# A change to a kernel

A Trainium2 kernel in raw Bass. Each change is traced through the code before it is run; then its result is given, and at the end why.

## The inputs

The reference program's inputs, by name, type and shape:

~~~text
x: float32 [6250, 128]
src: int32 [106250]
dst: int32 [106250]
edge_attr_64: float32 [106250, 64]
L0_gnn_W1: float32 [3, 128, 256]
L0_gnn_b1: float32 [3, 256]
L0_gnn_gamma: float32 [3, 256]
L0_gnn_beta: float32 [3, 256]
L0_gnn_W2: float32 [3, 256, 128]
L0_gnn_b2: float32 [3, 128]
L1_gnn_nw0: float32 [64, 128]
L1_gnn_ew0: float32 [64, 64]
L1_gnn_fnw0: float32 [128, 128]
L1_gnn_fnb0: float32 [128]
L1_gnn_few0: float32 [128, 128]
L1_gnn_feb0: float32 [128]
L1_gnn_g0: float32 [128]
L1_gnn_b0: float32 [128]
L1_gnn_nw1: float32 [64, 128]
L1_gnn_ew1: float32 [64, 128]
L1_gnn_fnw1: float32 [128, 128]
L1_gnn_fnb1: float32 [128]
L1_gnn_few1: float32 [128, 128]
L1_gnn_feb1: float32 [128]
L1_gnn_g1: float32 [128]
L1_gnn_b1: float32 [128]
L1_gnn_nw2: float32 [64, 128]
L1_gnn_ew2: float32 [64, 128]
L1_gnn_fnw2: float32 [128, 128]
L1_gnn_fnb2: float32 [128]
L1_gnn_few2: float32 [128, 128]
L1_gnn_feb2: float32 [128]
L1_gnn_g2: float32 [128]
L1_gnn_b2: float32 [128]
~~~

## The kernel

This version passes the check below. Parts that the changes do not touch are left out, as marked.

~~~python
from contextlib import ExitStack
import concourse.bass as bass
from concourse import mybir
F32, I32, BF16 = mybir.dt.float32, mybir.dt.int32, mybir.dt.bfloat16
ALU = mybir.AluOpType
ACT = mybir.ActivationFunctionType
AX = mybir.AxisListType.X
N, E, D, DE, HID, HALF = 6250, 106250, 128, 64, 256, 64
ROW = D + HALF
L = 3
P = 128
TILE = 125
SPLIT = TILE // 16 * 16
CH = 250
NCH = N // CH
J = 4
GE = P * J
NG = -(-E // GE)
LAST = E - (NG - 1) * GE
W = P // 3
NP = N + W
GT = NG // 2
RING = 8
# ... lines 24 to 29 stand in the diff
        self.base, self.off = base, off
    def __sub__(self, lag):
        return At(self.base, self.off - lag)
    def inside(self, n):
        return self.base is not None or 0 <= self.off < n
    def times(self, m, c=0):
        return self.off * m + c if self.base is None else self.base * m + (self.off * m + c)
def pipeline(e, n, unroll, peel, tail, body):
    end = peel + (n - peel - 1) // unroll * unroll
    for i in range(peel):
        body(At(None, i))
    with e.Fori(peel, end, unroll) as base:
        base = e.bass.s_assert_within(base, peel, end - unroll,
                                      skip_runtime_bounds_check_because="the loop counts by its step")
        for u in range(unroll):
            body(At(base, u))
    for i in range(end, n + tail):
        body(At(None, i))
def wait(e, sem, i, m=1, c=None):
    v = i.times(m, m if c is None else c)
    if not isinstance(v, int) or v > 0:
        e.wait_ge(sem, v)
def gnn_kernel(nc, a, out):
    with ExitStack() as ctx:
        def sb(name, shape, dt=F32):
            return ctx.enter_context(nc.sbuf_tensor(name, shape, dt))
# ... lines 56 to 67 left out
        acc = sb("acc", [P, 2, NP])
        hid = acc
# ... lines 70 to 80 left out
        onehot = sb("onehot", [P, RING, J, P])
# ... lines 82 to 90 left out
        shifts = sb("shifts", [1, NG], I32)
# ... lines 92 to 95 left out
        row_i, row_f = ([slot[0:GT, 2 * t + h, 0:GE] for h in range(2)] for t in (1, 2))
        relw = [slot[0:GT, 6, h * GE // 2:(h + 1) * GE // 2].bitcast(BF16) for h in range(2)]
        ident = sb("ident", [P, P])
        iota_w = sb("iota_w", [P, W])
# ... lines 100 to 106 stand in the diff
        sh = sb("sh", [P, 2 * NCH])
        cmax = sb("cmax", [P, NCH])
        small = sb("small", [P, 16])
        row = sb("row", [1, 2, NG])
        xmax = sb("xmax", [P, 2 * NCH])
        negc = sb("negc", [P, 1])
        flag = sb("flag", [1, 1], I32)
        params = sb("params", [P, 7 + 2 * HID])
        b1, gam, bet, b2 = params[:, 0:2], params[:, 2:4], params[:, 4:6], params[:, 6:7]
        W1 = params[:, 7:7 + HID]
        W2 = params[:, 7 + HID:7 + 2 * HID].rearrange("p (h m) -> p h m", h=2)
        vecs = sb("vecs", [P, 4 * L])
        ps = [ctx.enter_context(nc.psum_tensor(f"ps{i}", [P, 512], F32)) for i in range(8)]
        def cols(i):
            return bass.ds(i.times(CH), CH) if not isinstance(i.times(CH), int) else slice(i.off * CH, (i.off + 1) * CH)
# ... lines 122 to 128 left out
        def pair(k, width=CH):
# ... lines 130 to 143 left out
        def setup_pool(e, S):
            e.memset(ident[:, :], 1.0).then_inc(S("const"), 1)
            e.wait_ge(S("const"), 1)
            e.affine_select(out=ident[:, :], in_=ident[:, :], compare_op=ALU.is_equal, fill=0.0, base=0,
                            pattern=[[-1, P]], channel_multiplier=1).then_inc(S("const"), 1)
            e.iota(iota_w[:, :], pattern=[[1, W]], base=0, channel_multiplier=0,
                   allow_small_or_imprecise_dtypes=True).then_inc(S("const"), 1)
# ... lines 151 to 156 stand in the diff
            e.wait_ge(S("zeros"), 3)
        def setup_dve(e, S):
            def then(ins):
                ins.then_inc(S("v"), 1)
# ... lines 161 to 167 stand in the diff
            then(e.tensor_tensor(iota_p[:, :], iota_t[:, 0:1], iota_t[:, 3:4], ALU.add))
            e.wait_ge(S("indices"), 16 * 4)
            for h in range(2):
                e.tensor_copy(row_f[h], row_i[h].bitcast(I32)).then_inc(S("row_f"), 1)
            e.tensor_copy(rel[:, :, :], dst_i).then_inc(S("rel"), 1)
            then(e.tensor_copy(start_f, start_i))
            e.wait_ge(S("row_f"), 2)
            for h in range(2):
                then(e.tensor_copy(small[0:GT, h:h + 1], row_f[h][:, 0:1]))
                e.tensor_scalar(relw[h], row_f[h], small[0:GT, h:h + 1], None, ALU.subtract).then_inc(S("relw"), 1)
            e.wait_ge(S("rel"), 1)
            then(e.tensor_tensor(rel[:, :, :], rel[:, :, :],
                                 start_f.rearrange("p (g o) -> p g o", o=1).broadcast_to([P, NG, J]), ALU.subtract))
            flat = rel[:, :, :].rearrange("p g j -> p (g j)")
            then(e.tensor_reduce(small[:, 2:3], flat, AX, ALU.max))
            then(e.tensor_reduce(small[:, 3:4], flat, AX, ALU.min))
            then(e.tensor_scalar(small[:, 3:4], small[:, 3:4], -float(W), None, ALU.mult))
            then(e.tensor_reduce(small[:, 8:9], small[:, 2:4], AX, ALU.max))
            e.sem_inc(S("worst"), 1)
            e.wait_ge(S("starts"), 16)
# ... lines 188 to 197 stand in the diff
                g = vecs[:, 4 * l + 2:4 * l + 3]
                then(e.tensor_scalar(g, g, (1.0 + EPS) ** -0.5, None, ALU.mult))
        def shift_pe(e, S):
            e.wait_ge(S("max_col"), 1)
            e.transpose(ps[2][0:1, 0:P], small[:, 11:12], ident[:, :]).then_inc(S("max_row"), 1)
            e.wait_ge(S("max_one"), 1)
            e.matmul(ps[3][:, 0:1], ones[:, :], small[0:1, 12:13], start=True, stop=True).then_inc(S("max_all"), 1)
        def shift_dve(e, S):
            e.tensor_reduce(small[:, 11:12], cmax[:, :], AX, ALU.max).then_inc(S("max_col"), 1)
            shift_rest(e, S)
        def shift_rest(e, S):
            e.wait_ge(S("max_row"), 1)
            e.tensor_reduce(small[0:1, 12:13], ps[2][0:1, 0:P], AX, ALU.max).then_inc(S("max_one"), 1)
            e.wait_ge(S("max_all"), 1)
            e.tensor_scalar(negc[:, :], ps[3][:, 0:1], -1.0, None, ALU.mult).then_inc(S("shift"), 1)
            e.tensor_scalar(small[0:1, 10:11], small[0:1, 12:13], RANGE, small[0:1, 10:11], ALU.is_gt, ALU.max).then_inc(S("shift"), 1)
            e.wait_ge(S("shift"), 2)
            e.tensor_copy(flag[0:1, 0:1], small[0:1, 10:11]).then_inc(S("shift"), 1)
        SHIFT = "max_col max_row max_one max_all shift".split()
        def row_stats(e, S, rows, i, t=None):
# ... lines 218 to 224 left out
            def then(ins):
                v[0] += 1
                ins.then_inc(S("scale"), 1)
                e.wait_ge(S("scale"), v[0])
# ... lines 229 to 259 left out
        def setup_phase():
            TILES = 2 * NCH
            PART = TILES // 5
# ... lines 263 to 290 left out
            def dve(e, S):
                for k in range(5):
                    at = slice(k * PART, (k + 1) * PART)
                    e.wait_ge(S(f"x{k}"), 32)
# ... lines 295 to 302 stand in the diff
                e.tensor_tensor(xmax[0:TILE, :], xmax[0:TILE, :], sc[0:TILE, :], ALU.mult).then_inc(S("xmax"), 1)
                e.wait_ge(S("xmax"), 6)
                e.tensor_tensor(xmax[0:TILE, :], xmax[0:TILE, :], sh[0:TILE, :], ALU.add).then_inc(S("xmax"), 1)
                e.wait_ge(S("xmax"), 7)
# ... lines 307 to 312 stand in the diff
                    e.wait_ge(S("turn"), i + 1)
                    e.tensor_copy(in_order(xT[:, i * STEP * TILE:i * STEP * TILE + n]), by_node(ps[4 + i % 4][:, 0:n])).then_inc(S("xT"), 1)
            def act(e, S):
                for k in range(5):
                    at = slice(k * PART, (k + 1) * PART)
                    by_sixteens(e, x_rows[:, at, :], a["x"][:, k * PART * D:(k + 1) * PART * D].rearrange("p (t d) -> p t d", d=D), S(f"x{k}"))
                row_roots(e, S)
                for i in range(STEPS):
                    if i >= 4:
                        e.wait_ge(S("turn"), i - 3)
                        e.wait_ge(S(TABLE[i % 4]), 32 * (i // 4))
                    for k, t in enumerate(tiles(i)):
                        ins = e.activation(hrow[i % 4][:, k, :], x_rows[:, t, :], ACT.Relu, bias=sh[0:TILE, t:t + 1],
# ... lines 326 to 336 stand in the diff
                    for k in range(len(tiles(i))):
                        ins = e.transpose(ps[4 + i % 4][:, k * TILE:(k + 1) * TILE], hrow[i % 4][:, k, :], ident[0:TILE, 0:TILE])
                    ins.then_inc(S("turn"), 1)
            names = ("zeros indices starts src weights vecs row_f rel relw rel_out const worst worst_row v x0 x1 x2 x3 x4 xmax "
                     "stats var root scale norm h turn xT").split() + TABLE + SHIFT
# ... lines 342 to 344 left out
        def node_general(who, e, S):
            if who == "dve":
                def step(i):
                    q = acc[:, 0, cols(i)]
                    e.reciprocal(q, acc[:, 0, cols(i)]).then_inc(S("quot"), 1)
                    wait(e, S("quot"), i, 3, 1)
                    e.tensor_tensor(q, q, acc[:, 1, cols(i)], ALU.mult).then_inc(S("quot"), 1)
                    wait(e, S("quot"), i, 3, 2)
                    e.tensor_tensor(q, q, xT[:, cols(i)], ALU.add).then_inc(S("quot"), 1)
# ... lines 354 to 358 left out
        def relay(sweeps):
            def part(who, e, S):
                before = 1
                if who == "dve":
                    e.sem_inc(S("baton"), 1)
                for turns in sweeps:
                    def lap(g):
                        for k, (owner, step) in enumerate(turns):
                            if owner == who:
                                e.wait_ge(S("baton"), g.times(len(turns), k + before))
                                begin(e, S)
                                step(e, S, g)
                                begin(e, S)
                                e.drain()
                                e.sem_inc(S("baton"), 1)
                    with e.Fori(0, NG - 1, 1) as base:
                        lap(At(base, 0))
                    lap(At(None, NG - 1))
                    before += len(turns) * NG
                e.wait_ge(S("baton"), before)
                e.drain()
# ... lines 380 to 382 left out
        def bias(l, k):
# ... lines 384 to 392 left out
        def all_gather(name, jobs):
            def step(e, S, g):
# ... lines 395 to 400 left out
                e.wait_ge(S("gather_all_" + name), g.times(m, m))
# ... lines 402 to 404 left out
        def take_destinations(name):
            def step(e, S, g):
                e.dma_start(drow[:, :], a["dst_pad"][one(g), :]).then_inc(S(name), 16)
                e.wait_ge(S(name), g.times(16, 16))
            return step
        def turn_rows(bank, rows, width=P):
# ... lines 411 to 414 left out
        def few0_of(e, bank, t, e0T):
            to = bank[:, :].rearrange("p (h t a q) -> p t h a q", h=2, t=2, a=2)[:, t, :, :, :]
            return e.matmul(to, few0_e[t][:, :], e0T.rearrange("p (h a) q -> p h a q", a=2), start=True, stop=True)
        def edges_general(attr, term):
            m, ex_m, exps = work[:, 0, :], work[:, 1:3, :], work[:, 1, :]
            eaT = work[:, 3, 0:2 * P]
            e0T = work[0:HALF, 5, :]
            er = ring[:, 1, :, 2 * D:2 * D + HALF]
            term_out = spare[:, 0, :]
# ... lines 424 to 437 left out
            def load_attr(e, S, g):
                e.dma_start(eaT, a["edge_attr"][one(g), :, :].rearrange("o p q -> (o p) q")).then_inc(S("all_ea"), 16)
                e.wait_ge(S("all_ea"), g.times(16, 16))
# ... lines 441 to 449 left out
            def few_e0(e, S, g):
# ... lines 451 to 454 left out
            def store_term(e, S, g):
                e.dma_start(e0_few[one(g), :, :].rearrange("o p q -> (o p) q"), term_out).then_inc(S("all_term"), 16)
                e.wait_ge(S("all_term"), g.times(16, 16))
# ... lines 458 to 475 left out
            def part(who, e, S):
                if who == "dve":
                    e.memset(greatest, 0.0)
                    e.memset(acc[:, 0, :], TINY)
                    e.memset(acc[:, 1, :], 0.0)
                    e.drain()
                passes(who, e, S)
                node_general(who, e, S)
            return part
        def edge_layers_general():
            X, A, T = work[:, 0, :], work[:, 1, :], work[:, 2, :]
            own, other = ring[:, 0, :, :], ring[:, 1, :, 0:ROW]
            dst_f = small[:, 0:J]
            def load_dst(e, S, g):
                e.dma_start(dst_cols[:, 0:J].rearrange("p (o j) -> p o j", o=1),
                            a["dst_pad"][one(g), :].rearrange("o (p j) -> p o j", j=J)).then_inc(S("all_cols"), 16)
                e.wait_ge(S("all_cols"), g.times(16, 16))
# ... lines 493 to 498 left out
            def load_term(e, S, g):
                e.dma_start(X, e0_few[one(g), :, :].rearrange("o p q -> (o p) q")).then_inc(S("all_term"), 16)
                e.wait_ge(S("all_term"), g.times(16, 16))
# ... lines 502 to 539 left out
        def gathers(e, S, i, table, dst, tag):
            s = i.off % RING
            wait(e, S("idx"), i)
# ... lines 543 to 549 left out
        def first_indices(e, S):
            for g in range(RING):
                e.activation(idx_ring[:, g, :], src_idx[:, g, :], ACT.Copy).then_inc(S("idx"), 1)
        def next_indices(e, S, i):
            if i.base is not None or i.off + RING < NG:
                e.activation(idx_ring[:, i.off % RING, :].rearrange("p (o j) -> p o j", o=1),
                             src_idx[:, bass.ds(i.times(1, RING), 1), :], ACT.Copy).then_inc(S("idx"), 1)
        def make_onehot(e, i, onehot=onehot):
            g = bass.ds(i.times(1), 1)
            to = rel[:, g, :].rearrange("p o j -> p (o j)").rearrange("p (j o) -> p j o", o=1).broadcast_to([P, J, W])
            at = iota_w[:, :].rearrange("p (o w) -> p o w", o=1).broadcast_to([P, J, W])
            return e.tensor_tensor(onehot[:, i.off % RING, :, 0:W], to, at, ALU.is_equal)
        def window_start(e, i):
            return e.value_load(starts[0:1, bass.ds(i.times(1), 1)], min_val=0, max_val=N - 1)
# ... lines 564 to 575 stand in the diff
            def attributes_used(e, S, k):
                if attr:
                    wait(e, S("e0"), k)
                else:
                    wait(e, S("sums"), k)
            def sync(e, S):
                e.dma_start(params[:, :], a["params"][layer, :, :]).then_inc(S("params"), 16)
                if both:
                    def step(i):
                        if i.inside(NG):
                            attributes_used(e, S, i - 4)
                            begin(e, S)
                            at = slice(i.off, i.off + 1) if i.base is None else bass.ds(i.times(1), 1)
                            e.dma_start(eaT[i.off % 4], a["edge_attr"][at, :, :].rearrange("o p q -> (o p) q")
                                        ).then_inc(S(f"ea{i.off % 4}"), 16)
                        if term and (i - 6).inside(NG):
                            k = i - 6
                            wait(e, S("term"), k)
                            begin(e, S)
                            dst = e0_few[bass.ds(k.times(1), 1), :, :].rearrange("o p q -> (o p) q")
                            e.dma_start(dst, term_out[k.off % 4]).then_inc(S(f"term_out{k.off % 4}"), 16)
                    pipeline(e, NG, RING, RING, 6, step)
                    if term:
                        for s in range(4):
                            e.wait_ge(S(f"term_out{s}"), 16 * (NG // 4))
                e.wait_ge(S("params"), 16)
            def pool(e, S):
                def step(i):
                    summed(e, S, i - RING)
                    gathers(e, S, i, msg_table, msg, layer)
                pipeline(e, NG, RING, RING, 0, step)
            def act(e, S):
                first_indices(e, S)
                e.activation(acc[:, 0, 0:N], xT, ACT.Copy).then_inc(S("kept"), 1)
                def step(i):
                    if i.inside(NG):
                        gathered(e, S, i, layer)
# ... lines 613 to 624 stand in the diff
                    if attr:
                        for h in range(J // 2):
                            ins = e.matmul(bank[:, c0 + h * P:c0 + (h + 1) * P], eaT[k.off % 4][:, h * P:(h + 1) * P],
                                           ew0_pair[:, :], start=True, stop=True)
                        return ins
                    return e.matmul(bank[:, c0:c0 + 2 * P], ew0_pair[:, :], eaT[k.off % 4], start=True, stop=True)
                def node_sums(k, bank):
                    s = k.off % RING
                    wait(e, S("mexp"), k)
                    wait(e, S("onehot"), k)
                    for n, rows in enumerate((ex, msg)):
                        for j in range(J):
                            ins = e.matmul(bank[:, n * P:(n + 1) * P], rows[:, s, j, :], onehot[:, s, j, :],
                                           start=(j == 0), stop=(j == J - 1))
                    return ins
                def step(i):
                    if not both and i.inside(NG):
# ... lines 642 to 651 stand in the diff
                        node_sums(k, bank)
                        wait(e, S("er"), k)
                        for j in range(J):
                            ins = e.matmul(bank[0:HALF, 2 * P:3 * P], er[k.off % RING][:, j, :], onehot[:, k.off % RING, j, :],
                                           start=(j == 0), stop=(j == J - 1))
                        ins.then_inc(S("sums"), 1)
# ... lines 658 to 666 stand in the diff
                        wait(e, S("e0T"), i - banks)
                        wait(e, S("acc"), i - lead - banks)
                        if i.inside(NG):
                            ins = attributes(i, bank, 2 * P)
# ... lines 671 to 677 stand in the diff
                    e.memset(t[:, 1, :], 0.0).then_inc(S("zero"), 1)
                e.wait_ge(S("zero"), 8)
                def onehot_of(i):
                    summed(e, S, i - RING)
                    make_onehot(e, i).then_inc(S("onehot"), 1)
# ... lines 683 to 689 stand in the diff
                        onehot_of(i)
                        if attr:
                            e0_by_edge(i)
                    if i.inside(NG):
                        s = i.off % RING
                        wait(e, S("exp"), i)
                        e.scalar_tensor_tensor(out=msg[:, s, :, :], in0=msg[:, s, :, :], scalar=EPS_MSG,
                                               in1=ex[:, s, :, :], op0=ALU.add, op1=ALU.mult).then_inc(S("mexp"), 1)
                    if (i - late).inside(NG):
# ... lines 699 to 701 left out
                        wait(e, S("acc"), k - 1)
                        new = ps[(k.off + lead) % banks][:, 0:2 * P].rearrange("p (k w) -> p k w", k=2)[:, :, 0:W]
                        e.tensor_tensor(sums[k.off % 4][:, :, 0:W], sums[(k.off - 1) % 4][:, :, bass.ds(by, W)], new,
                                        ALU.add).then_inc(S("acc"), 1)
                        if attr:
# ... lines 707 to 709 left out
                            e.tensor_tensor(place, place, ps[k.off % banks][0:HALF, 2 * P:2 * P + W], ALU.add).then_inc(S("agg0"), 1)
                    if term and i.inside(NG):
                        wait(e, S("sums"), i)
                        wait(e, S("few_e0"), i - RING)
                        e.tensor_scalar(er[i.off % RING], ps[i.off % banks][:, 2 * P:4 * P].rearrange("p (j c) -> p j c", j=J), 0.0,
                                        None, ALU.max).then_inc(S("e0T"), 1)
# ... lines 716 to 719 left out
                    if (i - late).inside(NG):
                        k = i - late
                        wait(e, S("acc"), k)
                        e.reciprocal(aggr[k.off % 4], sums[k.off % 4][:, 0, 0:W]).then_inc(S("over"), 1)
                    if (i - late - 1).inside(NG):
# ... lines 725 to 727 left out
                        wait(e, S("acc"), k)
                        e.tensor_tensor(t, t, sums[k.off % 4][:, 1, 0:W], ALU.mult).then_inc(S("quot"), 1)
                    if (i - late - 2).inside(NG):
                        k = i - late - 2
                        w = window_start(e, k)
                        if k.base is None and k.off == 0:
                            e.wait_ge(S("kept"), 1)
                        wait(e, S("quot"), k)
# ... lines 736 to 744 stand in the diff
                e.wait_ge(S("params"), 16)
            general = general_part(edges_general(attr, term))
# ... lines 747 to 753 stand in the diff
            def pool(e, S):
                if last:
                    return
                def step(i):
                    wait(e, S("x_new"), i)
                    begin(e, S)
# ... lines 760 to 782 stand in the diff
                e.wait_ge(S("root"), 1)
                then(e.reciprocal(sc[:, 0:2], sc[:, 0:2]))
                then(e.tensor_tensor(sc[:, 0:2], sc[:, 0:2], gam[:, :], ALU.mult))
                then(e.tensor_tensor(sh[:, 0:2], mean, sc[:, 0:2], ALU.mult))
                then(e.tensor_tensor(sh[:, 0:2], bet[:, :], sh[:, 0:2], ALU.subtract))
                e.sem_inc(S("norm"), 1)
                def out_rows(i):
                    if i.inside(NCH):
# ... lines 791 to 796 left out
                        e.tensor_scalar(b, ps[i.off % 4][:, 0:CH], b2[:, :], 0.0, ALU.add, ALU.max).then_inc(S("x_new"), 1)
# ... lines 798 to 803 left out
                    if last and (i - 2).inside(NCH):
                        k = i - 2
                        at = slice(2 * k.off, 2 * k.off + 2) if k.base is None else bass.ds(k.times(2), 2)
# ... lines 807 to 814 left out
                    if not last and (i - 1).inside(NCH):
                        k = i - 1
                        wait(e, S("x_new"), k)
                        c = slice(k.off, k.off + 1) if k.base is None else bass.ds(k.times(1), 1)
                        e.tensor_reduce(cmax[:, c], xc[k.off % 4], AX, ALU.max).then_inc(S("cmax"), 1)
                if last:
                    e.wait_ge(S("x_in"), 32)
                pipeline(e, NCH, 4, 8, 3 if last else 2, out_rows)
                if not last:
# ... lines 824 to 836 stand in the diff
                def out_rows(i):
                    if i.inside(NCH):
                        wait(e, S("W2"), i - 4)
                        for h in range(2):
                            ins = e.activation(hr[i.off % 4][:, h, :], hid[:, h, cols(i)], ACT.Relu,
                                               bias=sh[:, h:h + 1], scale=sc[:, h:h + 1])
# ... lines 843 to 855 stand in the diff
                        wait(e, S("x_new"), i - 4)
                        for h in range(2):
                            ins = e.matmul(ps[i.off % 4][:, 0:CH], W2[:, h, :], hr[i.off % 4][:, h, :],
# ... lines 859 to 871 left out
            def sync(e, S):
# ... lines 873 to 886 left out
                    by_sixteens(e, rows_of(msg_table, i), hrow[i.off % 4], S(TABLE[i.off % 4]))
                pipeline(e, NCH, 4, 4, 0, step)
                stores(e, S, TABLE, NCH)
# ... lines 890 to 896 stand in the diff
            nrow = [ring[0:TILE, 4 + b, 2, 0:2 * D].rearrange("p (k d) -> p k d", k=2) for b in range(4)]
            hrow = [ring[0:TILE, 4 + b, 0:2, 0:ROW] for b in range(4)]
            xc = [work[:, 0, b * 256:b * 256 + CH] for b in range(2)]
            x1 = [work[:, 1 + b // 2, b % 2 * 256:b % 2 * 256 + CH] for b in range(4)]
            parts = [slot[0:TILE, b, 0:3 * ROW].bitcast(BF16).rearrange("p (k q d) -> p k q d", k=2, q=3) for b in range(4)]
            rest = [spare[0:TILE, b, 0:2 * ROW].rearrange("p (k d) -> p k d", k=2) for b in range(2)]
            zero = spare[0:W, 2, 0:3 * ROW // 2].bitcast(BF16)
            def pe(e, S):
                def step(i):
# ... lines 906 to 913 left out
                    if (i - 2).inside(NCH):
# ... lines 915 to 917 left out
                        e.matmul(ps[2 + k.off % 2][:, 0:CH], lin["nw0"][:, :], xc[k.off % 2], start=True, stop=True).then_inc(S("nw0"), 1)
                    if (i - 3).inside(NCH):
# ... lines 920 to 922 left out
                        e.matmul(ps[4][:, 0:CH], lin["fnw0"][:, :], Z0[:, cols(k)], start=True, stop=True).then_inc(S("fnw0"), 1)
                    if (i - 5).inside(NCH):
# ... lines 925 to 927 left out
                        e.matmul(ps[5][:, 0:CH], nw1_pair[:, :], x1[k.off % 4], start=True, stop=True).then_inc(S("nw1"), 1)
# ... lines 929 to 938 left out
            def act(e, S):
                row_roots(e, S)
                def step(i):
# ... lines 942 to 944 left out
                    if (i - 2).inside(NCH):
                        k = i - 2
                        wait(e, S("nw0"), k)
                        e.activation(Z0[HALF:P, cols(k)], ps[2 + k.off % 2][HALF:P, 0:CH], ACT.Relu).then_inc(S("h0"), 1)
                    if (i - 3).inside(NCH):
# ... lines 950 to 952 left out
                        e.activation(x1[k.off % 4], ps[4][:, 0:CH], ACT.Relu, bias=bias(0, 0)).then_inc(S("y"), 1)
                    if (i - 5).inside(NCH):
                        k = i - 5
                        wait(e, S("nw1"), k)
                        e.activation(Z1[HALF:P, cols(k)], ps[5][HALF:P, 0:CH], ACT.Relu).then_inc(S("h1"), 1)
                pipeline(e, NCH, 4, 8, 5, step)
            def dve(e, S):
                e.memset(zero, 0.0).then_inc(S("zero"), 1)
                row_scales(e, S)
                def step(i):
                    if (i - 1).inside(NCH):
# ... lines 964 to 966 left out
                        e.tensor_copy(in_order(xc[k.off % 2]), by_node(ps[k.off % 2][:, 0:CH])).then_inc(S("xc"), 1)
                    if (i - 4).inside(NCH):
                        k = i - 4
                        wait(e, S("y"), k)
                        e.tensor_scalar(x1[k.off % 4], x1[k.off % 4], bias(0, 2), bias(0, 3), ALU.mult, ALU.add).then_inc(S("x1"), 1)
                    if (i - 6).inside(NCH):
# ... lines 973 to 985 left out
                        e.tensor_tensor(rest[b % 2], hrow[b], parts[b][:, :, 0, :], ALU.subtract).then_inc(S("high"), 1)
                pipeline(e, NCH, 4, 12, 6, step)
            def pool(e, S):
                def step(i):
                    b = i.off % 4
                    begin(e, S)
                    e.memset(Z1[0:HALF, cols(i)], 0.0).then_inc(S("z"), 1)
                    e.memset(Z2[:, cols(i)], 0.0).then_inc(S("z"), 1)
# ... lines 994 to 999 left out
                    e.tensor_tensor(parts[b][:, :, 2, :], rest[b % 2], parts[b][:, :, 1, :], ALU.subtract).then_inc(S("low"), 1)
                for i in range(NCH):
                    step(At(None, i))
                e.memset(Z1[0:HALF, N:NP], 0.0).then_inc(S("z"), 1)
                e.memset(Z2[:, N:NP], 0.0).then_inc(S("z"), 1)
                e.wait_ge(S("z"), 2 * NCH + 2)
            def sync(e, S):
                e.wait_ge(S("zero"), 1)
                e.dma_start(h_parts[N:NP, :, :].rearrange("r k d -> r (k d)"), zero).then_inc(S("zeros"), 16)
# ... lines 1009 to 1026 left out
        def edge_layers_phase():
# ... lines 1028 to 1030 left out
            left = xT_all[:, RING * GE:(RING + 1) * GE].rearrange("p (j c) -> p j c", j=J)
# ... lines 1032 to 1035 left out
            def sync(e, S):
                def step(i):
                    if i.inside(NG):
# ... lines 1039 to 1043 left out
                        at = bass.ds(i.times(1), 1)
# ... lines 1045 to 1047 left out
                        for q in range(3):
                            e.dma_start(window[q * W:(q + 1) * W, s, :], h_parts[bass.ds(w, W), q, :]).then_inc(S(f"window{s}"), 16)
                        e.dma_start(X1[s], e0_few[at, :, :].rearrange("o p q -> (o p) q")).then_inc(S(f"term{s}"), 16)
# ... lines 1051 to 1063 left out
            def pe(e, S):
                def step(i):
# ... lines 1066 to 1080 left out
                    if (i - 2).inside(NG):
# ... lines 1082 to 1084 left out
                        turn(e, S, k, ps[3 + k.off % 2], D, HALF, D).then_inc(S("turn2"), 1)
# ... lines 1086 to 1098 left out
                    if (i - 7).inside(NG):
# ... lines 1100 to 1103 left out
                        wait(e, S("onehot"), k)
# ... lines 1105 to 1110 left out
            def act(e, S):
                first_indices(e, S)
                def by_edge(k, bank, c0, name):
                    return e.activation(ring[:, k.off % RING, :, c0:c0 + HALF],
                                        bank[:, :].rearrange("p (j c) -> p j c", j=J)[:, :, 0:HALF], ACT.Relu).then_inc(S(name), 1)
                def step(i):
                    if i.inside(NG):
# ... lines 1118 to 1121 left out
                        e.activation(A[i.off % 2], X1[i.off % RING], ACT.Relu, bias=bias(0, 1)).then_inc(S("A"), 1)
# ... lines 1123 to 1125 left out
                    if (i - 6).inside(NG):
                        k = i - 6
                        wait(e, S("left"), k)
                        e.activation(parts[k.off % 2][1], left, ACT.Copy).then_inc(S("mid"), 1)
                    if (i - 5).inside(NG):
# ... lines 1131 to 1133 left out
                        e.activation(parts[k.off % 2][0], ring[:, k.off % RING, :, ROW:ROW + D], ACT.Copy).then_inc(S("high"), 1)
                    if (i - 3).inside(NG):
# ... lines 1136 to 1138 left out
                        e.activation(C[k.off % 2], ps[5][:, :], ACT.Relu, bias=bias(1, 1)).then_inc(S("C"), 1)
# ... lines 1140 to 1143 left out
            def dve(e, S):
# ... lines 1145 to 1149 left out
                def step(i):
# ... lines 1151 to 1154 left out
                    if i.inside(NG):
                        s = i.off % RING
                        wait(e, S("turn1"), i)
                        wait(e, S(f"term{s}"), i, 2, 16 - 2 * s)
# ... lines 1159 to 1164 left out
                    if (i - 8).inside(NG):
# ... lines 1166 to 1169 left out
                        for half, Z in ((slice(0, HALF), Z1), (slice(HALF, P), Z2)):
                            place = Z[half, bass.ds(w, W)]
                            e.tensor_tensor(place, place, ps[7][half, 0:W], ALU.add).then_inc(S("agg"), 1)
                    if (i - 4).inside(NG):
                        k = i - 4
                        wait(e, S("sums"), k - RING)
                        make_onehot(e, k, onehot_b).then_inc(S("onehot"), 1)
                    if (i - 6).inside(NG):
                        k = i - 6
                        wait(e, S("mid"), k)
                        e.tensor_tensor(parts[k.off % 2][2], left, parts[k.off % 2][1], ALU.subtract).then_inc(S("low"), 1)
                    if (i - 5).inside(NG):
# ... lines 1182 to 1184 left out
                        e.tensor_tensor(left, ring[:, k.off % RING, :, ROW:ROW + D], parts[k.off % 2][0],
                                        ALU.subtract).then_inc(S("left"), 1)
# ... lines 1187 to 1192 left out
        def output_phase():
# ... lines 1194 to 1198 left out
            def pe(e, S):
                def step(i):
                    if i.inside(NCH):
                        wait(e, S("y"), i - 2)
                        e.matmul(ps[i.off % 2][:, 0:CH], lin["fnw1"][:, :], Z1[:, cols(i)], start=True, stop=True).then_inc(S("fnw1"), 1)
                    if (i - 1).inside(NCH):
# ... lines 1205 to 1207 left out
                        e.matmul(ps[2 + k.off % 2][0:HALF, 0:CH], lin["nw2"][:, 0:HALF], y[k.off % 2], start=True, stop=True).then_inc(S("nw2"), 1)
# ... lines 1209 to 1272 left out
        for made in ((hidden_phase(),) * 2, edge_layers_phase(), (output_phase(),) * 2):
# ... lines 1274 to 1280 left out
            def S(name):
                if name.startswith("gather"):
                    if name not in gather_sems:
                        gather_sems[name] = sem(name)
                    return gather_sems[name]
                return shared[turn][used.index(name)]
            return S
        block = ctx.enter_context(nc.Block())
        def program(e, who):
# ... lines 1290 to 1297 left out
            def run(list_of_phases):
                for name, used, parts in list_of_phases:
                    if who == "sync" and done:
                        last, turn = done[-1]
# ... lines 1302 to 1329 left out
def laid_out(x, np):
# ... lines 1331 to 1353 left out
    return dict(
# ... lines 1355 to 1360 left out
        params=np.concatenate([halves(x["L0_gnn_b1"]), halves(x["L0_gnn_gamma"]), halves(x["L0_gnn_beta"]),
# ... lines 1362 to 1377 left out
~~~

## The check

Each version is built for the chip and then run in the instruction-level simulator with its race detector on. The run must end, and the outputs must be finite and agree with the reference within bounds. A version can fail by a data race, a semaphore race, a deadlock, NaN or inf, wrong values, a read of memory that it has not written, or a refusal by the build. The simulator fills memory that was never written with NaN and refuses most reads of bytes that still belong to an earlier tile. The race detector takes semaphore waits and drains, with what follows from them, as order. Queue order serves between TensorE's matmuls and transposes, except in the row-tile case below; on another engine it does not order a compute instruction's write after an earlier compute instruction's read, whatever the distance. It also counts as data races, when nothing orders them, two engines on one PSUM bank and 32-partition quadrant, reads included; two matmuls from different row tiles of one tiling mode into one bank and quadrant; and two Pool instructions in which different Q7 cores both read or both write the same 16 partitions, the cores being counted from each operand's start partition. A wait on an engine's compute instruction covers its earlier compute instructions. Most reads of SBUF or PSUM bytes last written under another tensor's name are refused, padding included.

## Change 1, to the kernel above

~~~diff
--- before.py
+++ after.py
@@ -24,6 +24,11 @@
 EPS_MSG, EPS = 1e-7, 1e-5
 TINY = 1e-37
 RANGE = 60.0
+HC = 31 * RING
+BEHIND = 3 * RING
+DONE = RING + 9
+NHC = (NG - BEHIND) // RING
+REST = (N - NHC * HC) // 3
 MATS = ["nw0", "few1", "fnw0", "fnw1", "fnw2", "nw2", "nw1", "ew0", "ew1", "ew2", "few0_e0", "few0_e1", "few0_h"]
 class At:
     def __init__(self, base, off):
@@ -100,7 +105,9 @@
         iota_p = sb("iota_p", [P, 1])
         iota_t = sb("iota_t", [P, 4])
         ones = sb("ones", [1, P])
-        stat = sb("stat", [P, 2, NCH, 6])
+        stat = sb("stat", [P, 2, (NHC + 3) * RING])
+        stat6 = sb("stat6", [P, 2, NHC + 3, 6])
+        ends = sb("ends", [1, NHC])
         mv = sb("mv", [P, 3, 2 * NCH])
         rstat = slot[0:TILE, 7, 0:2 * NCH * 6].rearrange("p (t s) -> p t s", s=6)
         sc = sb("sc", [P, 2 * NCH])
@@ -151,6 +158,8 @@
             e.iota(iota_t[:, 0:1], pattern=[[0, 1]], base=0, channel_multiplier=1,
                    allow_small_or_imprecise_dtypes=True).then_inc(S("const"), 1)
             e.memset(ones[:, :], 1.0).then_inc(S("const"), 1)
+            e.iota(ends[:, :], pattern=[[HC, NHC]], base=HC, channel_multiplier=0,
+                   allow_small_or_imprecise_dtypes=True).then_inc(S("const"), 1)
             e.memset(xT_all[:, N:NP], 0.0).then_inc(S("zeros"), 1)
             e.memset(Z0[:, :], 0.0).then_inc(S("zeros"), 1)
             e.memset(onehot[:, :, :, :], 0.0).then_inc(S("zeros"), 1)
@@ -161,7 +170,7 @@
                 then.n += 1
                 e.wait_ge(S("v"), then.n)
             then.n = 0
-            e.wait_ge(S("const"), 5)
+            e.wait_ge(S("const"), 6)
             then(e.tensor_scalar(iota_t[:, 1:2], iota_t[:, 0:1], float(W), -float(W), ALU.is_ge, ALU.mult))
             then(e.tensor_scalar(iota_t[:, 2:3], iota_t[:, 0:1], 2.0 * W, -float(W), ALU.is_ge, ALU.mult))
             then(e.tensor_tensor(iota_t[:, 3:4], iota_t[:, 1:2], iota_t[:, 2:3], ALU.add))
@@ -188,10 +197,16 @@
             then(e.tensor_copy(row[:, 0, :], starts[:, :]))
             then(e.memset(row[:, 1, :], 0.0))
             then(e.tensor_tensor(row[:, 1, 1:NG], row[:, 0, 1:NG], row[:, 0, 0:NG - 1], ALU.subtract))
+            then(e.tensor_reduce(small[0:1, 13:14], row[:, 1, :], AX, ALU.min))
+            then(e.tensor_scalar(small[0:1, 13:14], small[0:1, 13:14], -float(W), None, ALU.mult))
+            then(e.tensor_tensor(ends[:, :], ends[:, :], row[:, 0, DONE + 1:DONE + 1 + NHC * RING:RING], ALU.subtract))
+            then(e.tensor_reduce(small[0:1, 14:15], ends[:, :], AX, ALU.max))
+            then(e.tensor_scalar(small[0:1, 14:15], small[0:1, 14:15], float(W), None, ALU.mult))
             then(e.tensor_scalar(row[:, 1, :], row[:, 1, :], float(W), 0.0, ALU.min, ALU.max))
             then(e.tensor_copy(shifts[:, :], row[:, 1, :]))
             e.wait_ge(S("worst_row"), 1)
-            then(e.tensor_reduce(small[0:1, 9:10], ps[0][0:1, 0:P], AX, ALU.max))
+            then(e.tensor_reduce(small[0:1, 15:16], ps[0][0:1, 0:P], AX, ALU.max))
+            then(e.tensor_reduce(small[0:1, 9:10], small[0:1, 13:16], AX, ALU.max))
             then(e.tensor_scalar(small[0:1, 10:11], small[0:1, 9:10], float(W), None, ALU.is_ge))
             e.wait_ge(S("vecs"), 16)
             for l in range(L):
@@ -295,8 +310,6 @@
                     e.tensor_reduce(xmax[0:TILE, at], x_rows[:, at, :], AX, ALU.max).then_inc(S("xmax"), 1)
                     for t in range(k * PART, (k + 1) * PART):
                         e.bn_stats(rstat[:, t, :], x_rows[:, t, :]).then_inc(S("stats"), 1)
-                    if k == 0:
-                        setup_dve(e, S)
                 e.wait_ge(S("stats"), TILES)
                 row_scales(e, S)
                 e.wait_ge(S("xmax"), 5)
@@ -307,6 +320,7 @@
                 e.memset(small[:, 11:12], 0.0).then_inc(S("xmax"), 1)
                 e.wait_ge(S("xmax"), 8)
                 e.tensor_reduce(small[0:TILE, 11:12], xmax[0:TILE, :], AX, ALU.max).then_inc(S("max_col"), 1)
+                setup_dve(e, S)
                 shift_rest(e, S)
                 for i in range(STEPS):
                     n = len(tiles(i)) * TILE
@@ -326,11 +340,12 @@
                                            scale=sc[0:TILE, t:t + 1])
                     ins.then_inc(S("h"), 1)
             def pe(e, S):
-                e.wait_ge(S("const"), 5)
-                e.wait_ge(S("worst"), 1)
-                e.transpose(ps[0][0:1, 0:P], small[:, 8:9], ident[:, :]).then_inc(S("worst_row"), 1)
-                shift_pe(e, S)
+                e.wait_ge(S("const"), 6)
                 for i in range(STEPS):
+                    if i == 4:
+                        e.wait_ge(S("worst"), 1)
+                        e.transpose(ps[0][0:1, 0:P], small[:, 8:9], ident[:, :]).then_inc(S("worst_row"), 1)
+                        shift_pe(e, S)
                     e.wait_ge(S("h"), i + 1)
                     if i >= 4:
                         e.wait_ge(S("xT"), i - 3)
@@ -564,12 +579,17 @@
         def edges_phase(layer):
             attr, term = layer == 0, layer == 1
             both = attr or term
-            lead, banks, late = (0, 4, 3) if attr else (3, 4, 3) if term else (0, 8, 7)
+            lead, banks, late = 3 if term else 0, 4, 3
             eaT = [work[:, s, 0:2 * P] for s in range(4)]
             er = [ring[:, s, :, 2 * D:2 * D + HALF] for s in range(RING)]
             term_out = [spare[:, b, :] for b in range(4)]
             sums = [work[:, s, 256:256 + 4 * W].rearrange("p (k w) -> p k w", k=2) for s in range(4)]
             aggr = [work[:, s, 256 + 4 * W:256 + 5 * W] for s in range(4)]
+            def chunk(t, at=0):
+                t = t - at
+                return t - BEHIND if t.off % RING == 0 and (t.base is not None or 0 <= t.off - BEHIND < NHC * RING) else None
+            def part(c):
+                return slice(c.times(31), c.times(31) + HC) if c.base is None else bass.ds(c.times(31), HC)
             def summed(e, S, k):
                 if k.base is not None or k.off >= 0:
                     wait(e, S("sums"), k, 1, 1 + lead)
@@ -613,12 +633,18 @@
                         e.activation(ex[:, i.off % RING, :, :], msg[:, i.off % RING, :, :], ACT.Exp,
                                      bias=negc[:, :]).then_inc(S("exp"), 1)
                         next_indices(e, S, i)
-                    if term and (i - 4).inside(NG):
-                        k = i - 4
+                    if term and (i - 2).inside(NG):
+                        k = i - 2
                         wait(e, S("few_e0"), k)
                         wait(e, S(f"term_out{k.off % 4}"), k, 4, -4 * (k.off % 4))
-                        e.activation(term_out[k.off % 4], ps[4 + k.off % 4][:, :], ACT.Copy).then_inc(S("term"), 1)
-                pipeline(e, NG, RING, RING, 4, step)
+                        e.activation(term_out[k.off % 4], ps[4 + k.off % 2][:, :], ACT.Copy).then_inc(S("term"), 1)
+                    c = chunk(i, 4)
+                    if c is not None:
+                        wait(e, S("W1"), c, 1, RING)
+                        for h in range(2):
+                            ins = e.activation(hid[:, h, part(c)], ps[6][:, h * 256:h * 256 + HC], ACT.Identity, bias=b1[:, h:h + 1])
+                        ins.then_inc(S("hid"), RING)
+                pipeline(e, NG, RING, 4 * RING, 4, step)
             def pe(e, S):
                 def attributes(k, bank, c0):
                     wait(e, S(f"ea{k.off % 4}"), k, 4, 16 - 4 * (k.off % 4))
@@ -642,10 +668,10 @@
                         wait(e, S("acc"), i - banks)
                         node_sums(i, ps[i.off % banks]).then_inc(S("sums"), 1)
                     if attr and i.inside(NG):
-                        wait(e, S("er"), i - 4)
-                        attributes(i, ps[4 + i.off % 4], 0).then_inc(S("e0"), 1)
-                    if attr and (i - 4).inside(NG):
-                        k = i - 4
+                        wait(e, S("er"), i - 2)
+                        attributes(i, ps[4 + i.off % 2], 0).then_inc(S("e0"), 1)
+                    if attr and (i - 2).inside(NG):
+                        k = i - 2
                         bank = ps[k.off % banks]
                         wait(e, S("acc"), k - banks)
                         wait(e, S("agg0"), k - banks)
@@ -658,9 +684,9 @@
                     if term and (i - lead - 1).inside(NG):
                         k = i - lead - 1
                         wait(e, S("e0T"), k)
-                        wait(e, S("term"), k - 4)
+                        wait(e, S("term"), k - 2)
                         for t in range(2):
-                            ins = few0_of(e, ps[4 + k.off % 4], t, er[k.off % RING])
+                            ins = few0_of(e, ps[4 + k.off % 2], t, er[k.off % RING])
                         ins.then_inc(S("few_e0"), 1)
                     if term and (i.inside(NG) or (i - lead).inside(NG)):
                         bank = ps[i.off % banks]
@@ -671,7 +697,17 @@
                         if (i - lead).inside(NG):
                             ins = node_sums(i - lead, bank)
                         ins.then_inc(S("sums"), 1)
-                pipeline(e, NG, RING, 2 * RING, 4, step)
+                    c = chunk(i, 2 if attr else lead)
+                    if c is not None:
+                        if c.base is None and c.off == 0:
+                            e.wait_ge(S("params"), 16)
+                        wait(e, S("node"), c, 1, DONE + 1)
+                        wait(e, S("hid"), c, 1, 0)
+                        for h in range(2):
+                            ins = e.matmul(ps[6][:, h * 256:h * 256 + HC], W1[:, h * P:(h + 1) * P], acc[:, 0, part(c)],
+                                           start=True, stop=True)
+                        ins.then_inc(S("W1"), RING)
+                pipeline(e, NG, RING, 4 * RING, 4, step)
             def dve(e, S):
                 for t in sums:
                     e.memset(t[:, 0, :], TINY).then_inc(S("zero"), 1)
@@ -683,7 +719,7 @@
                 def e0_by_edge(k):
                     wait(e, S("e0"), k)
                     summed(e, S, k - RING)
-                    e.tensor_scalar(er[k.off % RING], ps[4 + k.off % 4][:, 0:J * HALF].rearrange("p (j c) -> p j c", j=J), 0.0, None,
+                    e.tensor_scalar(er[k.off % RING], ps[4 + k.off % 2][:, 0:J * HALF].rearrange("p (j c) -> p j c", j=J), 0.0, None,
                                     ALU.max).then_inc(S("er"), 1)
                 def step(i):
                     if i.base is None and i.off == 0:
@@ -736,9 +772,17 @@
                         wait(e, S("node"), k - 1)
                         e.tensor_tensor(acc[:, 0, bass.ds(w, W)], aggr[k.off % 4], xT_all[:, bass.ds(w, W)],
                                         ALU.add).then_inc(S("node"), 1)
-                pipeline(e, NG, RING, 2 * RING, late + 2, step)
+                    c = chunk(i, 7)
+                    if c is not None:
+                        wait(e, S("hid"), c, 1, RING)
+                        for h in range(2):
+                            st = stat[:, h, slice(c.off, c.off + 6) if c.base is None else bass.ds(c.times(1), 6)]
+                            ins = e.bn_stats(st, hid[:, h, part(c)])
+                        ins.then_inc(S("stats"), RING)
+                pipeline(e, NG, RING, 4 * RING, late + 2, step)
+                e.wait_ge(S("stats"), NHC * RING)
             names = ["params", "kept", "over", "quot", "node", "issued", "er", "exp", "e0", "agg0", "mexp", "acc", "sums", "zero",
-                     "onehot", "idx"] + ["e0T", "few_e0", "term"] + [f"{n}{s}" for n in ("ea", "term_out") for s in range(4)]
+                     "onehot", "idx", "W1", "hid", "stats"] + ["e0T", "few_e0", "term"] + [f"{n}{s}" for n in ("ea", "term_out") for s in range(4)]
             def general_sync(e, S):
                 e.dma_start(params[:, :], a["params"][layer, :, :]).then_inc(S("params"), 16)
                 edges_general(attr, term)("sync", e, S)
@@ -747,7 +791,10 @@
             general["sync"] = general_sync
             return (("edges", names, dict(sync=sync, pool=pool, act=act, pe=pe, dve=dve)),
                     ("general edges", ["issued", "params", "quot"] + ALL, general))
-        def nodes_phase(last):
+        def nodes_phase(last, whole):
+            left = [(NHC * HC + n * REST, REST) for n in range(3)]
+            left = [(c * HC, HC) for c in range(NHC)] + left if whole else left
+            first = 0 if whole else NHC
             hr = [work[:, b, 0:2 * CH].rearrange("p (h n) -> p h n", h=2) for b in range(4)]
             xc = [work[:, 4 + b // 2, b % 2 * 256:b % 2 * 256 + CH] for b in range(4)]
             hrow = [ring[0:TILE, b, 0, 0:2 * D].rearrange("p (k d) -> p k d", k=2) for b in range(4)]
@@ -760,23 +807,20 @@
                     e.tensor_copy(xT[:, cols(i)], xc[i.off % 4]).then_inc(S("x_kept"), 1)
                 pipeline(e, NCH, 4, 4, 0, step)
             def dve(e, S):
-                def stats(k):
-                    wait(e, S("hid"), k)
+                for n, (at, width) in enumerate(left):
+                    e.wait_ge(S("hid"), n + 1)
                     for h in range(2):
-                        if k.base is None:
-                            st = stat[:, h, k.off, :]
-                        else:
-                            st = stat[:, h, bass.ds(k.times(1), 1), :].rearrange("p o s -> p (o s)")
-                        e.bn_stats(st, hid[:, h, cols(k)]).then_inc(S("stats"), 1)
-                pipeline(e, NCH, 5, 5, 0, stats)
-                e.wait_ge(S("stats"), 2 * NCH)
+                        c = (first + n) * RING
+                        e.bn_stats(stat[:, h, c:c + 6], hid[:, h, at:at + width]).then_inc(S("stats"), 1)
+                e.wait_ge(S("stats"), 2 * len(left))
                 v = [0]
                 def then(ins):
                     v[0] += 1
                     ins.then_inc(S("scale"), 1)
                     e.wait_ge(S("scale"), v[0])
+                then(e.tensor_copy(stat6[:, :, :, :], stat[:, :, :].rearrange("p h (c s) -> p h c s", s=RING)[:, :, :, 0:6]))
                 for h in range(2):
-                    then(e.bn_aggr(mv[:, h, 0:2], stat[:, h, :, :].rearrange("p c s -> p (c s)")))
+                    then(e.bn_aggr(mv[:, h, 0:2], stat6[:, h, :, :].rearrange("p c s -> p (c s)")))
                 mean, var = (mv[:, 0:2, k] for k in range(2))
                 then(e.tensor_scalar(sc[:, 0:2], var, EPS, None, ALU.add))
                 e.sem_inc(S("var"), 1)
@@ -824,13 +868,12 @@
                     e.wait_ge(S("cmax"), NCH)
                     shift_dve(e, S)
             def act(e, S):
-                def hidden(i):
-                    wait(e, S("W1"), i)
+                for n, (at, width) in enumerate(left):
+                    e.wait_ge(S("W1"), n + 1)
                     for h in range(2):
-                        ins = e.activation(hid[:, h, cols(i)], ps[i.off % 5][:, h * 256:h * 256 + CH], ACT.Identity,
+                        ins = e.activation(hid[:, h, at:at + width], ps[n % 5][:, h * 256:h * 256 + width], ACT.Identity,
                                            bias=b1[:, h:h + 1])
                     ins.then_inc(S("hid"), 1)
-                pipeline(e, NCH, 5, 5, 0, hidden)
                 e.wait_ge(S("var"), 1)
                 e.activation(sc[:, 0:2], sc[:, 0:2], ACT.Sqrt).then_inc(S("root"), 1)
                 e.wait_ge(S("norm"), 1)
@@ -843,13 +886,13 @@
                         ins.then_inc(S("hr"), 1)
                 pipeline(e, NCH, 4, 4, 0, out_rows)
             def pe(e, S):
-                def hidden(i):
-                    wait(e, S("hid"), i - 5)
+                for n, (at, width) in enumerate(left):
+                    if n >= 5:
+                        e.wait_ge(S("hid"), n - 4)
                     for h in range(2):
-                        ins = e.matmul(ps[i.off % 5][:, h * 256:h * 256 + CH], W1[:, h * P:(h + 1) * P], acc[:, 0, cols(i)],
+                        ins = e.matmul(ps[n % 5][:, h * 256:h * 256 + width], W1[:, h * P:(h + 1) * P], acc[:, 0, at:at + width],
                                        start=True, stop=True)
                     ins.then_inc(S("W1"), 1)
-                pipeline(e, NCH, 5, 5, 0, hidden)
                 def out_rows(i):
                     if i.inside(NCH):
                         wait(e, S("hr"), i)
@@ -890,7 +933,7 @@
             names = "W1 hid issued mid_out x_in row_stats x_new x_kept stats scale var root norm W2 turn cmax hr rows".split() + TABLE + SHIFT
             return ("nodes", names, dict(sync=sync, pool=pool, act=act, pe=pe, dve=dve))
         for layer in range(L):
-            for made in (edges_phase(layer), (nodes_phase(layer == L - 1),) * 2):
+            for made in (edges_phase(layer), [nodes_phase(layer == L - 1, whole) for whole in (False, True)]):
                 phases.append(made[0])
                 general_phases.append(made[1])
         def hidden_phase():
~~~

### Trace

1. Hunks in order.
 - Constants: NG=208, HC=248, BEHIND=24, DONE=17, NHC=184//8=23, REST=(6250-5704)//3=182.
 - Buffers: `stat` becomes [P,2,208]; `stat6` [P,2,26,6] and `ends` [1,23] are new.
 - setup_pool: a sixth `const` increment; the waits become 6.
 - setup_dve: checks into small[0:1,13:16]; the call moves after `max_col`.
 - Setup pe: `worst_row` and shift_pe move to i==4.
 - edges_phase: banks 4 and late 3 for every layer, ps[4:6] instead of ps[4:8], chunks on ps[6] with W1, hid and stats stepping by 8, peel 32.
 - nodes_phase(last, whole): Python loops over `left`; two variants are built.

2. Buffers. `stat` plus `stat6` plus `ends` add under 2 KiB per partition; the total cannot be formed from the printed lines. `ends` is written by Pool iota as 248, 496, ... and DVE waits `const` 6 before reading it.

3. Guard. `row[:, 0, DONE + 1:DONE + 1 + NHC * RING:RING]` is 18:202:8, so 23 entries, matching `ends`. ends[c] = 248(c+1) - starts[18+8c]. Any positive integer times 42 reaches `is_ge W`. A negative shift does the same through column 13, computed before row[:,1] is clamped. Columns 13, 14 and 15 are all written on partition 0 before the reduce of 13:16, each through `then`, which waits. Column 12 is not in that reduce. Unsuitable data therefore selects the general path.

4. Can the moved setup deadlock? DVE in setup_dve waits `worst_row`. PE gives it at i==4, after i=0..3, which wait only `h` 1..4. ACT gives those without `turn` or TABLE waits, which begin at i>=4, and needs only row_scales, which DVE runs before setup_dve. `worst` precedes `worst_row` in DVE's order. PE then finds `max_col` set, and `max_row` and `max_one` follow in shift_rest. DVE's first `xT` copy comes afterwards, while PE i=4 waits `xT` 1 only after its shift block. No cycle. Banks ps[0], ps[2], ps[3] differ from ps[4:8].

5. Does the move expose an alias? ACT's hrow writes used to follow setup_dve; now they can run beside its reads of row_i, row_f, dst_i. row_i, row_f and relw are slots 2 to 6, rstat is slot 7. Where setup's hrow and dst_i lie is in left-out lines. The printed lines show no overlap, but this stays open as the residual risk.

6. Chunk arithmetic. With peel 32, end = 32 + 175//8*8 = 200, so base is 32..192. ACT, at=4: i=28 gives t=24, c=0. In the loop only u=4 has off 0, so c=base-24 = 8..168. In the tail i=204 gives c=176. That is 23 chunks. PE fires at i=26 (attr), 27 (term) or 24 (layer 2); DVE at i=31. All first chunks fall in the peel, and c=176 comes at i=202, 203, 200 and 207, inside each tail. Columns are 31c..31c+248: c=176 ends at 5704, and the dynamic range 248..5456 lies inside 6292. `stat` c..c+6 reaches 182 of 208; the leftovers start at 184, 192, 200 and end at 206.

7. Is acc final when PE reads it? `wait(e, S("node"), c, 1, DONE + 1)` needs c+18, so groups 0..c+17 are written. Group c+18 starts at or above 31c+248 by the guard and later starts do not decrease. Thus no later DVE write touches the chunk, even after ACT overwrites it as hid. Columns no group wrote come from the ACT copy `kept`, which DVE waits before the first node write, so PE is ordered behind it too. The final node sum reads xT_all, not acc.

8. Semaphores of the chunk. W1 becomes c+8 after chunk c and ACT waits c+8. PE's next write of ps[6] waits hid c, meaning the previous chunk was read by ACT; c=0 needs none. DVE waits hid c+8. The increment sits on the second of two instructions, and a wait covers the earlier one. Params: PE waits 16 at c=0, and ACT reads b1 after W1, so it is ordered. The Trainium skill's overview gives 1 as the compute-semaphore increment; here it is 8. Whether a larger step is refused the skill does not say, so a small build risk remains.

9. PSUM. The h=0 and h=1 matmuls share ps[6], each with start=True. The PSUM page says a second first_mm clears bits, not data, and neither group accumulates further, so both halves stand. 256+248=504 columns fit in 512. ACT reads while PE is elsewhere, held by hid.

10. Two banks for attr. PE step i waits er(i-2) before rewriting ps[4+i%2]; DVE step i-3 gives it (step 0 gives er(0)), needing e0(i-2). Node sums of k=i-2 wait er(k) and acc(k-4). DVE step j needs sums(j-3), from PE step j-1. No cycle, and PE tail 4 reaches k=207 at i=209.

11. Two banks for term. ACT step i waits few_e0(i-2), made at PE step i+2. That step needs mexp(i-1) (exp from ACT step i-1), e0T(i-2), acc(i-5) and term(i-4), the last from ACT step i-2. ea(i+2) from sync needs sums(i-2) and term(i-4). term_out for k-4 = i-6 is issued at sync step i, needing term(i-6). All lie behind ACT step i. PE chunks up to step i+1 need node of group i-9, from DVE step i-4, and a hid from ACT several steps back. No deadlock.

12. Layer 2. With banks 4, PE step i waits acc(i-4), from DVE step i-1, which needs sums(i-4). The chunk at step i needs node of group i-7, from DVE step i-2, needing sums(i-5). Both are already issued. sums and aggr have four slots, as the other layers use with late 3.

13. Nodes. Fast: three pieces of 182 from 5704 to 6250. Whole: 26 pieces. PE reuses ps[n%5] after hid n-4. ACT writes hid after W1 n+1, on columns no later matmul reads. DVE waits each hid, and `stats` 2*len(left). `stat6` takes six of every eight floats, so the unwritten columns 6 and 7 are never read. DVE's edge-phase stats end with a wait of 184. Widths 248 and 182 differ; the aggregation must weight by the counts in the six stats, on which the skill is silent. Three names bring edges to 33 semaphores, below setup's list.

14. Weighing. No certain fault appears. The riskiest new access is ACT's in-place hid write into acc while DVE still writes windows there; `wait(e, S("node"), c, 1, DONE + 1)` together with the `ends` guard closes it. Remaining doubts, in order: an alias in left-out lines giving a race in setup, then the increment of 8. The forecast is a pass.

Verdict before the run: it passes the check (chance of passing: 75 in 100).

### Result

The version passed the check. It also gave the right result on a Trainium2 chip.

## Why change 1 passed

A near version deadlocked:

~~~text
DeadlockException: Deadlock detected!
simulate(): machine quiescent with 21 timeline(s) still parked — deadlock:
  core 0 I-10664: parked on SemWait { wait: SyncWait { sync_type: semaphore, id: 159, ant_name: Some("phase1_sem17"), wait_mode: sem_ge_imm, wait_value: Some(1), wait_reg: None }, receive_overhead_ns: 29 }
  core 0 I-18720: parked on SemWait { wait: SyncWait { sync_type: semaphore, id: 150, ant_name: Some("phase1_sem8"), wait_mode: sem_ge_imm, wait_value: Some(28), wait_reg: None }, receive_overhead_ns: 11 }
[cut]
~~~

From that version to this one:

~~~diff
--- before.py
+++ after.py
@@ -703,5 +703,5 @@
                             e.wait_ge(S("params"), 16)
                         wait(e, S("node"), c, 1, DONE + 1)
-                        wait(e, S("hid"), c)
+                        wait(e, S("hid"), c, 1, 0)
                         for h in range(2):
                             ins = e.matmul(ps[6][:, h * 256:h * 256 + HC], W1[:, h * P:(h + 1) * P], acc[:, 0, part(c)],
~~~

The change could most easily have broken at the first chunk in the TensorE stream. There `wait(e, S("hid"), c, 1, 0)` guards reuse of `ps[6]`. In `wait`, leaving out the fourth and fifth arguments gives `i.times(1, 1)`, which is c+1. With `1, 0` the value is c, and `if not isinstance(v, int) or v > 0` skips the wait at c=0.

`hid` rises by 8 per chunk, only after ACT has waited `W1` at c+8, and `W1` comes from the matmuls behind this wait. At chunk c the earlier chunks have raised `hid` to exactly c, so c says that `ps[6]` has been read; c+1 can never be met.

The near version asked for c+1. Its message has an instruction parked on `phase1_sem17` for 1. Entry 17 of the edges `names`, counted from 0, is `hid`, so this is likely TensorE at c=0. Entry 8 is `e0`. If the phase is layer 0, TensorE reaches c=0 at i=26, after `e0` has counted to 27, so the wait for 28 fits a consumer starved by it, DVE.

The deciding rule, that a wait must not need an increment caused only by what stands behind it, follows from the code; the message confirms it.

The trace in hindsight. Step 8 decided it: "PE's next write of ps[6] waits hid c" and "c=0 needs none" are the very point on which the near version hung.

Step 11 is false in "ea(i+2) from sync needs sums(i-2) and term(i-4)": at sync step i+2 that load is issued before the wait on `term` for i-4, so it needs only term(i-5), from step i+1.

Step 13 is false in "Three names bring edges to 33 semaphores": 16+3+3+8 is 30.

Step 5 left the aliases of setup open on left-out lines; the simulator reported no race there. Step 8's doubt about the increment of 8 is settled by the build, the simulator and the right result on the chip. Step 13 left the weighting of unequal widths open; the outputs agreed.

To carry over. When a change adds a producer-consumer loop through one PSUM bank with stepped semaphore counts, compute the reuse wait for the first chunk and check that its value can be reached by increments that do not depend on the instruction behind it.
